# A change to a kernel

A Trainium2 kernel in raw Bass. Each change is traced through the code before it is run; then its result is given, and at the end why.

## The inputs

From the reference program:

~~~python
kernel_name = 'mk_flamingo_gated_d2_seqx_r8_c51c4e'
~~~

The reference program's inputs, by name, type and shape:

~~~text
x: float32 [8, 128, 512]
ctx_4096: float32 [8, 128, 512]
g_xattn: float32 [2]
g_ffn: float32 [2]
L0_xattn_Wq: float32 [512, 4096]
L0_xattn_Wk: float32 [512, 1024]
L0_xattn_Wv: float32 [512, 1024]
L0_xattn_Wo: float32 [4096, 512]
L0_xattn_q_norm_w: float32 [128]
L0_xattn_k_norm_w: float32 [128]
L0_ffn_A: float32 [8, 16, 512]
L0_ffn_B: float32 [8, 512, 16]
L0_ffn_Wr: float32 [8, 512]
L0_ffn_br: float32 [8]
L1_xattn_Wq: float32 [1536, 512]
L1_xattn_Wk: float32 [384, 512]
L1_xattn_Wv: float32 [384, 512]
L1_xattn_Wo: float32 [512, 1536]
L1_ffn_W_gate: float16 [1792, 512]
L1_ffn_W_up: float16 [1792, 512]
L1_ffn_W_down: float16 [512, 1792]
~~~

## The kernel

This version passes the check below. Parts that the changes do not touch are left out, as marked.

~~~python
from contextlib import ExitStack
import concourse.bass as bass
from concourse import mybir
F32 = mybir.dt.float32
F32R = mybir.dt.float32r
F16 = mybir.dt.float16
BF16 = mybir.dt.bfloat16
ALU = mybir.AluOpType
ACT = mybir.ActivationFunctionType
AX = mybir.AxisListType
P = 128
BATCH, SEQ, D = 8, 128, 512
KC = D // P
NT = BATCH
TOK = BATCH * SEQ
NH = 4
HALF = 4 * SEQ
KV = 2 * SEQ
VS = 4
LN_EPS = 1e-5
RMS_EPS = 1e-6
EXPERTS, RANK = 8, 16
LW = P + EXPERTS
LORA_GAIN = EXPERTS * 2.0
FF = 1792
MT = FF // P
MD = 8
XS = 2.0 ** 11
NORM2 = 2.0 ** -30
QC = 2.0 ** -15
VC = 2.0 ** -15.5
PSCALE = 2.0 ** 14
QSCALE = 2.0 ** 15
TINY = 1e-24
C_SUM = 9
class Layer:
    def __init__(self, groups, head_dim, first0, name):
        self.groups, self.hd, self.first0, self.name = groups, head_dim, first0, name
        self.qw = NH * head_dim
        self.kvw = 2 * head_dim
        self.oc = self.qw // P
L0 = Layer(8, 128, 0, "a")
L1 = Layer(4, 96, 8, "c")
N0 = L0.groups * NT
N = N0 + L1.groups * NT
GROUPS = L0.groups + L1.groups
def layer_of(n):
    return L0 if n < N0 else L1
def place(n):
    first = N0 - 2 * NT
    if first <= n < N0:
        return L0.groups - 2 + (n - first) % 2, (n - first) // 2
    return divmod(n, NT)
def layer_of_group(g):
    return L0 if g < L0.groups else L1
def o_blocks(g):
    return 4 * g if g <= L0.groups else 4 * L0.groups + 3 * (g - L0.groups)
def projected(n):
    if n - 1 < N0:
        return n - 1 if n >= 1 else None
    return n - 2 if n - 2 >= N0 else None
ROWS0 = 4
SETS = ((0, 1), (1, 3), (3, NT))
def set_of(t):
    return 0 if t < 1 else 1 if t < 3 else 2
def beside(n):
    def tile(t):
        return t if 0 <= t < NT else None
    def second(m):
        return tile(m // 2) if m % 2 == 0 else None
    first = N0 - 2 * NT + 3
    return (tile(n + 4) if n + 4 >= 4 and n < 4 else None, second(n - first), second(n - first - 1),
            second(n - first - 2), tile(n - (N - NT) - 3))
def set_of_group(g):
    if g < L0.groups - 2:
        return g % 2
    return 2 if g == L0.groups - 2 else (g + 1) % 2
def last_step(g):
    return max(n for n in range(N) if place(n)[0] == g)
def owner_before(g):
    return max((h for h in range(g) if set_of_group(h) == set_of_group(g)), default=None)
# ... lines 82 to 100 left out
def turned_by_dma(k, t):
    return k in (1, 2) or k == 0 and t >= ROWS0
# ... lines 103 to 117 left out
def build(nc, a):
    with ExitStack() as ctx:
        def sb(name, n, dt=F32):
            return ctx.enter_context(nc.sbuf_tensor(name, [P, n], dt))
        def sem(name):
            return ctx.enter_context(nc.semaphore(name))
        def chunks(ap, n):
            return ap.rearrange("p (k n) -> p k n", k=n)
        def pair(name, n):
            return tuple(sb(f"{name}_{which}", n, F16)[:, :] for which in ("hi", "lo"))
        NS = len(SETS)
        down_at = []
        def sb_at(name, n, dt=F32):
            down_at.append((nc.sbuf_base + 31) // 32 * 32)
            return sb(name, n, dt)
# ... lines 133 to 174 left out
        kn = sb("kn", KV)
        xn = [sb(f"xn{i}", D)[:, :] for i in range(2)]
        xt = chunks(sb("x", NT * D)[:, :], NT)
        junk = sb("junk", 6 * P, BF16)
        k_weight, q_weight = sb("k_weight", P)[:, :], sb("q_weight", P)[:, :]
        lora_act = [sb(f"lora_act{i}", P)[:, :] for i in range(2)]
        hT = [tuple(sb(f"hT{i}_{w}", D, F32R)[:, :] for w in ("hi", "lo")) for i in range(2)]
# ... lines 182 to 187 left out
        def down_w(m):
            return (down_first[:, m, :] if m < 4 else down_rest[0][:, m - 4, :] if m < 8
                    else down_rest[1][:, m - 8, :] if m < 10 else down_rest[2][:, m - 10, :])
# ... lines 191 to 206 left out
        cs, ics, cs2 = sb("cs", NS), sb("ics", NS), sb("cs2", NS)
        alpha = chunks(sb("alpha", 2 * NS)[:, :], 2)
        kb = sb("kb", 2 * NS)
        iu, iu_s = sb("iu", NS), sb("iu_s", NS)
# ... lines 211 to 213 left out
        es, ty = chunks(sb("es", 3 * NS)[:, :], 3), chunks(sb("ty", 3 * NS)[:, :], 3)
        ksum, kvar, kr = sb("ksum", 4), sb("kvar", 4), sb("kr", 4)
        qsum, qvar, rq = sb("qsum", 2 * NH), sb("qvar", 2 * NH), sb("rq", 4 * NH)
        mx, nb, sums, sums_in, rs = (sb(name, NH) for name in ("mx", "nb", "sums", "sums_in", "rs"))
        lg, lmx, lsum, lrs = sb("lg", 2 * EXPERTS), sb("lmx", 2), sb("lsum", 2), sb("lrs", 2)
        l_inv, tg_lora = sb("l_inv", 1), sb("tg_lora", 2)
        bank = [ctx.enter_context(nc.psum_tensor(f"bank{i}", [P, 512], F32)) for i in range(8)]
        SUMS = 3 * P
        def norm_bank(k, t):
            return bank[2 if k == 0 and t == 0 else 4 if k == 3 and t >= NT - 2 else 3]
        def kv_bank(n):
            return bank[5 if n in (1, 3) else 7]
        def q_bank(n):
            return bank[4 if n == 1 else 6]
        def xn_slot(k, t):
            return k - 1 if k in (1, 2) else t % 2
        def rows_slot(k):
            return n_rows[1 if k == 2 else 0]
        def rows_before(k, t):
            return t - ROWS0 if k == 0 else t
        def norm_ready(engine, k, t):
            if turned_by_dma(k, t):
                engine.wait_ge(norm[k].moved, 16 * (rows_before(k, t) + 1))
            else:
                engine.wait_ge(norm[k].lo, t + 1)
# ... lines 239 to 258 left out
        kv_done, q_done, s_done, pv_done, y_done = (sem(f"{n}_done") for n in ("kv", "q", "s", "pv", "y"))
        ksq_done, kvar_done, kr_done = sem("ksq_done"), sem("kvar_done"), sem("kr_done")
        vhi_done, vlo_done, kn_done = sem("vhi_done"), sem("vlo_done"), sem("kn_done")
        khi_done, klo_done, kturned = sem("khi_done"), sem("klo_done"), sem("kturned")
        qhi_done, qlo_done, qturned = sem("qhi_done"), sem("qlo_done"), sem("qturned")
        qsq_done, qvar_done, rq_done = sem("qsq_done"), sem("qvar_done"), sem("rq_done")
# ... lines 265 to 279 left out
        def q_src(g):
            L = layer_of_group(g)
            w = a["wq_" + L.name].rearrange("(k p) n -> p k n", p=P)
            return w[:, :, bass.ds((g - L.first0) * L.qw, L.qw)]
        def kv_src(g):
            L = layer_of_group(g)
            w = a["wkv_" + L.name].rearrange("(k p) n -> p k n", p=P)
            return w[:, :, bass.ds((g - L.first0) * L.kvw, L.kvw)]
        def o_src(g):
            L = layer_of_group(g)
            w = a["wo_" + L.name].rearrange("(n p) m -> p n m", p=P)
            return w[:, bass.ds((g - L.first0) * L.oc, L.oc), :]
        def q_cols(g, k):
            w = layer_of_group(g).qw
            return slice(k * w, (k + 1) * w)
        def kv_cols(g, k):
            w = layer_of_group(g).kvw
            return slice(k * w, (k + 1) * w)
        def kv_part(w, g, j):
            L = layer_of_group(g)
            return chunks(w[:, 0:KC * L.kvw], KC)[:, :, j * L.hd:(j + 1) * L.hd]
        def group_pair(s, g):
            return s[:, 2 * (g % 3):2 * (g % 3) + 2]
        def lora_part(w, j):
            return chunks(w, KC)[:, :, 0:P] if j == 0 else chunks(w, KC)[:, :, P:LW]
        def in_step(kind, stage, n):
            found = [g for g in range(1, GROUPS) if making(kind, g)[stage] == n]
            return found[0] if found else None
        def weight_chunks(n):
            if n == 0:
                return [("o", 0, j) for j in range(4)]
            return [(kind, g, j) for kind in ("kv", "q", "o") for g in range(1, GROUPS)
                    for j, at in enumerate(making(kind, g)[3]) if at == n]
# ... lines 313 to 315 left out
        def _(sp):
# ... lines 317 to 319 left out
            def load_x(i, tiles):
                sp.dma_start(xt[:, tiles, :], x_src[:, tiles, :]).then_inc(in_x[i], 16)
            def load_context(i):
                cols = slice(SETS[i][0] * P, SETS[i][1] * P)
                sp.dma_start(craw[:, :, cols], ctx_src[:, :, cols]).then_inc(in_ctx[i], 16)
            def load_q(g):
                L = layer_of_group(g)
                sp.wait_ge(wq_done, KC * g)
                sp.dma_start(chunks(raw_q[:, 0:KC * L.qw], KC), q_src(g)).then_inc(in_q, 16)
            def load_kv(g):
                L = layer_of_group(g)
                sp.wait_ge(wkv_done, 2 * g)
                sp.dma_start(chunks(raw_kv[:, 0:KC * L.kvw], KC), kv_src(g)).then_inc(in_kv, 16)
            def load_o(g):
                L = layer_of_group(g)
                if g >= 1:
                    sp.wait_ge(wo_done, o_blocks(g))
                sp.dma_start(chunks(raw_o[:, 0:L.oc * D], L.oc), o_src(g)).then_inc(in_o, 16)
            def turn(n, i):
                sp.wait_ge(plo_done, NH * n + 2 * i + 2)
                if n >= 2:
                    sp.wait_ge(pv_done, n - 1)
                sp.dma_start_transpose(turned_in[:, n % 2, i], halves[:, i, :]).then_inc(pturned[i], 16)
            def turn_q(n):
                sp.wait_ge(qlo_done, n + 1)
                if n >= 2:
                    sp.wait_ge(s_done, 2 * (n - 1))
                sp.dma_start_transpose(q_half[n % 2], q_rows[:, :]).then_inc(qturned, 16)
            def turn_k(n):
                sp.wait_ge(klo_done, n + 1)
                if n >= 2:
                    sp.wait_ge(s_done, 2 * (n - 1))
                sp.dma_start_transpose(k_half[n % 2], k_rows[:, :]).then_inc(kturned, 16)
            def turn_norm(k, t):
                sp.wait_ge(norm[k].row_lo, rows_before(k, t) + 1)
                sp.dma_start_transpose(xT_all[:, :, t * P:(t + 1) * P], rows_slot(k)).then_inc(norm[k].moved, 16)
            def move_o(n):
                sp.wait_ge(olo_done, n + 1)
                o, rest = oT[n % 2], P - L1.hd
                for c in range(L1.oc):
                    sp.dma_start(o[L1.hd:P, :, c, :], o[rest * c:rest * (c + 1), :, L1.oc, :]).then_inc(omoved[n % 2], 16)
            def step(n):
                S, T = n + 1, n + 3
                norm0, norm1, lora, norm2, norm3 = beside(n)
                if n - 1 >= N0:
                    move_o(n - 1)
                if norm0 is not None and n > 0:
# ... lines 367 to 388 left out
            for half, done in enumerate((in_q_first, in_q)):
                k = slice(2 * half, 2 * half + 2)
                sp.dma_start(chunks(raw_q, KC)[:, k, :], q_src(0)[:, k, :]).then_inc(done, 16)
            for w, name in ((q_weight, "q_norm_w"), (k_weight, "k_norm_w")):
                sp.dma_start(w, a[name].partition_broadcast(P)).then_inc(in_norm_w, 16)
            load_context(1)
# ... lines 395 to 424 left out
        def _(pe):
            def mm3(out, w, m, start=False, stop=False):
                pe.matmul(out, w[0], m[0], start=start, stop=False)
                pe.matmul(out, w[0], m[1], start=False, stop=False)
                return pe.matmul(out, w[1], m[0], start=False, stop=stop)
            def cols(w, sl):
                return w[0][:, sl], w[1][:, sl]
            def tile_of(src, k, t):
                return tuple(w[:, k, t * P:(t + 1) * P] for w in src)
            def awake(n):
                for _ in range(n):
                    pe.transpose(bank[4][:, 0:P], ident[:, :], ident[:, :])
            def norm_turn(k, t):
                pe.wait_ge(norm[k].xn, t + 1)
                if k == 0 and t >= 3:
                    pe.wait_ge(norm[0].lo, t)
                if k == 3 and 1 <= t < NT - 2:
                    pe.wait_ge(norm[3].lo, t)
                if k == 3 and t == NT - 2:
                    pe.wait_ge(olo_done, N)
                if k == 3 and t == NT - 1:
                    pe.wait_ge(norm[3].lo, t)
                for c in range(KC):
                    last = pe.transpose(norm_bank(k, t)[:, c * P:(c + 1) * P], xn[xn_slot(k, t)][:, c * P:(c + 1) * P],
                                        ident[:, :])
                last.then_inc(norm[k].turned, 1)
            def kv_proj(n, sources=(0, 1), first=True, last=True):
                L, (g, t) = layer_of(n), place(n)
                if n >= 2 and first:
                    pe.wait_ge(kn_done, 2 * (n - 1) if n <= 4 else 2 * n)
                if t == 0 and first:
                    pe.wait_ge(wkv_done, 2 * g + 2)
                for i in sources:
                    if n < NT and i == 0:
                        pe.wait_ge(ctx_lo, t + 1)
                    if n < NT and i == 1:
                        norm_ready(pe, 0, t)
                    if i == 1 and N0 <= n < N0 + NT:
                        norm_ready(pe, 2, t)
                    out = kv_bank(n)[:, i * L.kvw:(i + 1) * L.kvw]
                    for k in range(KC):
                        done = mm3(out, tile_of((cT, xT)[i], k, t), cols(wkv[set_of_group(g)], kv_cols(g, k)), start=k == 0,
                                   stop=k == KC - 1)
                if last:
                    done.then_inc(kv_done, 1)
            def q_proj(n):
                L, (g, t) = layer_of(n), place(n)
                if n >= 2:
                    before = 1 if n == 2 else n
                    pe.wait_ge(qlo_done, before)
                    if before <= N0:
                        pe.wait_ge(qsq_done, NH * before)
                if n < NT:
                    norm_ready(pe, 0, t)
                if N0 <= n < N0 + NT:
                    norm_ready(pe, 2, t)
                for k in range(KC):
# ... lines 482 to 486 left out
            def scores(n):
                L = layer_of(n)
                pe.wait_ge(kturned, 16 * (n + 1))
                pe.wait_ge(qturned, 16 * (n + 1))
                if n >= 1:
                    pe.wait_ge(exp_done, NH * n)
                for h in range(NH):
                    q = [q_half[n % 2][0:L.hd, c * NH + h, :] for c in range(2)]
                    k = [k_half[n % 2][0:L.hd, 2 * c:2 * c + 2, :].rearrange("p s q -> p (s q)") for c in range(2)]
                    last = mm3(bank[h // 2][:, (h % 2) * KV:(h % 2 + 1) * KV], q, k, start=True, stop=True)
                    if h % 2:
                        last.then_inc(s_done, 1)
            def values(n):
                L = layer_of(n)
# ... lines 501 to 507 left out
                for kt in range(2):
                    last = mm3(bank[4][0:L.hd, :], [w[:, kt, 0:L.hd] for w in v[n % VS]],
                               [turned_out[:, n % 2, c, kt] for c in range(2)], start=kt == 0, stop=kt == 1)
                last.then_inc(pv_done, 1)
            def project(n):
                L, (g, t) = layer_of(n), place(n)
                pe.wait_ge(olo_done, n + 1)
                if L is L1:
                    pe.wait_ge(omoved[n % 2], 16 * L1.oc * ((n - N0) // 2 + 1))
                if n == 0:
                    pe.wait_ge(kn_done, 8)
                if n >= 1:
                    pe.wait_ge(yadd_done, n)
# ... lines 521 to 526 left out
            def sum_squares(out, first, n):
                for i in range(n):
                    last = pe.matmul(out, ones[:, :], ssq[:, first + i:first + i + 1], start=i == 0, stop=i == n - 1)
                return last
# ... lines 531 to 551 left out
            def lora_project(t):
                norm_ready(pe, 1, t)
                pe.wait_ge(lw_done, 3)
                for k in range(KC):
                    last = mm3(bank[2][:, 0:LW], tile_of(xT, k, t), [w[:, k * LW:(k + 1) * LW] for w in lw],
                               start=k == 0, stop=k == KC - 1)
                last.then_inc(lora_proj, 1)
            def lora_turn(t):
                pe.wait_ge(lora_scaled, t + 1)
                pe.transpose(bank[2][:, 0:P], lora_act[t % 2], ident[:, :]).then_inc(lora_turned, 1)
            def lora_project_out(t):
                pe.wait_ge(lora_lo, t + 1)
                if t >= 1:
                    pe.wait_ge(lora_added, t)
                mm3(bank[3][:, :], tT[t % 2], lb, start=True, stop=True).then_inc(lora_out, 1)
            def step(n):
                S, T, Y = n + 1, n + 3, projected(n)
# ... lines 569 to 696 left out
        def _(act):
            def copy(out, in_, scale=1.0):
                return act.activation(out, in_, ACT.Copy, scale=scale)
            def squares(out, in_, total, scale=1.0):
                return act.activation(out, in_, ACT.Square, scale=scale, accum_out=total)
            def norm_hi(k, t):
                act.wait_ge(norm[k].turned, t + 1)
                copy(xT[0][:, :, t * P:(t + 1) * P], chunks(norm_bank(k, t)[:, :], KC)).then_inc(norm[k].hi, 1)
            def norm_row_hi(k, t):
                act.wait_ge(norm[k].xn, t + 1)
                if t >= 1:
                    act.wait_ge(norm[k].moved, 16 * t)
                copy(rows_slot(k)[:, 0:D], xn[xn_slot(k, t)]).then_inc(norm[k].row_hi, 1)
            def square_context(i):
                cols = slice(SETS[i][0] * P, SETS[i][1] * P)
                act.wait_ge(in_ctx[i], 16)
                squares(cT[1][:, :, cols], craw[:, :, cols], ssq[:, C_SUM + i:C_SUM + i + 1]).then_inc(ssq_c, 1)
            def context_hi(t):
                i = set_of(t)
                act.wait_ge(cs_done, i + 1)
                copy(cT[0][:, :, t * P:(t + 1) * P], craw[:, :, t * P:(t + 1) * P], cs[:, i:i + 1]).then_inc(ctx_hi, 1)
            def square_kv(g):
                act.wait_ge(in_kv, 16 * (g + 1))
                if owner_before(g) is not None:
                    act.wait_ge(kv_done, last_step(owner_before(g)) + 1)
                if set_of_group(g) == 2:
                    act.wait_ge(lw_done, 3)
                for j in range(2):
                    squares(kv_part(wkv[set_of_group(g)][1], g, j), kv_part(raw_kv, g, j), ssq[:, j:j + 1]).then_inc(ssq_kv, 1)
            def square_q(g, half):
                w = KC // 2 * layer_of_group(g).qw
                sl = slice(half * w, (half + 1) * w)
                if g == 0 and half == 0:
                    act.wait_ge(in_q_first, 16)
                else:
                    act.wait_ge(in_q, 16 * (g + 1))
                if owner_before(g) is not None:
                    act.wait_ge(q_done, last_step(owner_before(g)) + 1)
                squares(wq[set_of_group(g)][1][:, sl], raw_q[:, sl], ssq[:, 2 + half:3 + half]).then_inc(ssq_q, 1)
            def square_o(g, half):
                sl = slice(half * 2 * D, min(2 * half + 2, layer_of_group(g).oc) * D)
                act.wait_ge(in_o, 16 * (g + 1))
                if owner_before(g) is not None:
                    act.wait_ge(y_done, last_step(owner_before(g)) + 1)
                squares(wo[set_of_group(g)][1][:, sl], raw_o[:, sl], ssq[:, 4 + half:5 + half]).then_inc(ssq_o, 1)
            def square_lora():
                act.wait_ge(in_lora, 32)
                for j in range(2):
                    squares(lora_part(lw[1], j), lora_part(raw_lw, j), ssq[:, 6 + j:7 + j]).then_inc(ssq_l, 1)
                squares(lb[1], raw_lb, ssq[:, 8:9]).then_inc(ssq_l, 1)
            def k_squares(n):
                act.wait_ge(kv_done, n + 1)
                if 1 <= n <= 3:
                    act.wait_ge(ksq_done, 2 * n)
                for i in range(2):
                    c = 2 * (n % 2) + i
                    squares(junk[:, i * P:(i + 1) * P], kv_bank(n)[:, i * L0.kvw:i * L0.kvw + L0.hd], ksum[:, c:c + 1]).then_inc(ksq_done, 1)
            def v_hi(n):
                L, c = layer_of(n), set_of(place(n)[1])
                act.wait_ge(kv_done, n + 1)
                act.wait_ge(alpha_done, 2 * c + 2)
                for i in range(2):
                    copy(v[n % VS][0][:, i, 0:L.hd], kv_bank(n)[:, i * L.kvw + L.hd:(i + 1) * L.kvw],
                         alpha[:, i, c:c + 1]).then_inc(vhi_done, 1)
            def q_hi(n):
                L = layer_of(n)
                act.wait_ge(q_done, n + 1)
                if n >= 1:
                    act.wait_ge(qturned, 16 * n)
                copy(q_piece[:, 0, :, 0:L.hd], chunks(q_bank(n)[:, 0:L.qw], NH), QC).then_inc(qhi_done, 1)
            def q_squares(n):
                act.wait_ge(q_done, n + 1)
                if n <= 1:
                    act.wait_ge(qlo_done, n + 1)
                if 1 <= n <= 3:
                    act.wait_ge(qsq_done, NH * n)
                for h in range(NH):
                    c = NH * (n % 2) + h
                    squares(junk[:, (2 + h) * P:(3 + h) * P], q_bank(n)[:, h * P:(h + 1) * P], qsum[:, c:c + 1], QC).then_inc(qsq_done, 1)
            def exps(n, i):
                act.wait_ge(nb_done, 2 * n + i + 1)
                for h in (2 * i, 2 * i + 1):
                    c, s = NH * (n % 4) + h, set_of(place(n)[1])
                    scale = rq[:, c:c + 1] if n < N0 else es[:, place(n)[0] % 3, s:s + 1]
                    act.activation(probs[:, h, :], bank[h // 2][:, (h % 2) * KV:(h % 2 + 1) * KV], ACT.Exp,
                                   bias=nb[:, h:h + 1], scale=scale, accum_out=sums[:, h:h + 1]).then_inc(exp_done, 1)
            def probs_high(n, i):
                act.wait_ge(rs_done, n + 1)
                if n >= 1:
                    act.wait_ge(pturned[i], 16 * n)
                for h in range(2):
                    m = 2 * i + h
                    copy(piece[:, i, 0, :, h, :], chunks(probs[:, m, :], 2), rs[:, m:m + 1]).then_inc(phi_done, 1)
            def o_hi(n):
                L = layer_of(n)
                act.wait_ge(pv_done, n + 1)
                if n >= 2:
                    act.wait_ge(y_done, n - 1)
                copy(oT[n % 2][0:L.hd, 0], chunks(bank[4][0:L.hd, :], NH), 1.0 / PSCALE).then_inc(ohi_done, 1)
            def lora_act_hi(t):
                act.wait_ge(lora_turned, t + 1)
                copy(tT[t % 2][0], bank[2][:, 0:P]).then_inc(lora_hi, 1)
            def router_exp(t):
                l8 = lg[:, (t % 2) * EXPERTS:(t % 2 + 1) * EXPERTS]
                act.wait_ge(lora_max, t + 1)
                act.activation(l8, l8, ACT.Exp, bias=lmx[:, t % 2:t % 2 + 1],
                               accum_out=lsum[:, t % 2:t % 2 + 1]).then_inc(lora_exp, 1)
            def weight_hi(kind, g, j):
                if kind == "q":
                    act.wait_ge(scale_q, g + 1)
                    sl = q_cols(g, j)
                    copy(wq[set_of_group(g)][0][:, sl], raw_q[:, sl], group_pair(s_q, g)[:, 0:1]).then_inc(wq_hi, 1)
                elif kind == "kv":
                    act.wait_ge(scale_kv, 2 * g + 2)
                    copy(kv_part(wkv[set_of_group(g)][0], g, j), kv_part(raw_kv, g, j), group_pair((s_k, s_v)[j], g)[:, 0:1]
                         ).then_inc(wkv_hi, 1)
                else:
                    act.wait_ge(scale_o, g + 1)
                    sl = slice(j * D, (j + 1) * D)
                    copy(wo[set_of_group(g)][0][:, sl], raw_o[:, sl], group_pair(s_o, g)[:, 0:1]).then_inc(wo_hi, 1)
            def step(n):
                S, T = n + 1, n + 3
                norm0, norm1, lora, norm2, norm3 = beside(n)
                if n >= 1:
                    o_hi(n - 1)
                g = in_step("kv", 1, n)
                if g is not None:
                    square_kv(g)
                g = in_step("q", 1, n)
                if g is not None:
                    square_q(g, 0)
                    square_q(g, 1)
                g = in_step("o", 1, n)
                if g is not None:
                    square_o(g, 0)
                    square_o(g, 1)
                if n == 20:
                    square_lora()
                if norm0 is not None:
                    context_hi(norm0)
                if T < N0:
                    k_squares(T)
                if T < N:
                    v_hi(T)
                if norm2 is not None:
                    norm_row_hi(2, norm2)
                if norm1 is not None:
                    norm_row_hi(1, norm1)
                if lora is not None:
                    router_exp(lora)
                if S < N:
                    exps(S, 0)
                    exps(S, 1)
                if T < N:
                    q_hi(T)
                if T < N0:
                    q_squares(T)
                if norm3 is not None:
                    norm_hi(3, norm3)
                if S < N:
                    probs_high(S, 0)
                if lora is not None:
                    lora_act_hi(lora)
                if S < N:
                    probs_high(S, 1)
                for chunk in weight_chunks(n):
                    weight_hi(*chunk)
            square_kv(0)
            norm_hi(0, 0)
# ... lines 866 to 903 left out
            def sigmoid(n):
                act.wait_ge(ff_gate, n + 1)
                if n >= 2:
                    act.wait_ge(ff_lo, n - 1)
                act.activation(hidden[n % 2], bank[6 if n < 3 else 4 + n % 2][:, :], ACT.Sigmoid, scale=1.0 / XS
                               ).then_inc(ff_sig, 1)
            def hidden_hi(n):
                act.wait_ge(ff_hidden, n + 1)
                copy(hT[n % 2][0], hidden[n % 2]).then_inc(ff_hi, 1)
            o_hi(N - 4)
            exps(N - 2, 0)
# ... lines 915 to 942 left out
        def _(dve):
            def low(out, in_, hi):
                return dve.tensor_tensor(out, in_, hi, ALU.subtract)
            def scaled_low(out, in_, scale, hi):
                return dve.scalar_tensor_tensor(out, in_, scale, hi, ALU.mult, ALU.subtract)
            def norm_stats(k, t):
                if k == 0:
                    dve.wait_ge(in_x[0 if t < 2 else 1 if t < 4 else 2], 16)
                elif k == 1:
                    dve.wait_ge(yadd_done, N0 - 2 * NT + 2 * t + 2)
                elif k == 2:
                    dve.wait_ge(lora_added, t + 1)
                else:
                    dve.wait_ge(yadd_done, N - NT + t + 1)
                dve.bn_stats(stats[:, 6 * t:6 * t + 6], xt[:, t, :]).then_inc(norm[k].stats, 1)
                dve.wait_ge(norm[k].stats, t + 1)
                dve.bn_aggr(moments[:, 2 * t:2 * t + 2], stats[:, 6 * t:6 * t + 6]).then_inc(norm[k].moments, 1)
            def norm_scale(k, t):
                dve.wait_ge(norm[k].rstd, t + 1)
                if k in (1, 2) and t >= 1:
                    dve.wait_ge(norm[k].row_lo, rows_before(k, t))
                if k in (0, 3) and t >= 2 and turned_by_dma(k, t - 2):
                    dve.wait_ge(norm[k].row_lo, rows_before(k, t - 2) + 1)
                if k in (0, 3) and t >= 2 and not turned_by_dma(k, t - 2):
                    dve.wait_ge(norm[k].turned, t - 1)
                dve.tensor_scalar(xn[xn_slot(k, t)], xt[:, t, :], moments[:, 2 * t:2 * t + 1], rstd[:, t:t + 1],
                                  ALU.subtract, ALU.mult).then_inc(norm[k].xn, 1)
            def norm_low(k, t):
                sl = slice(t * P, (t + 1) * P)
                dve.wait_ge(norm[k].hi, t + 1)
                low(xT[1][:, :, sl], chunks(norm_bank(k, t)[:, :], KC), xT[0][:, :, sl]).then_inc(norm[k].lo, 1)
            def context_low(t):
                sl = slice(t * P, (t + 1) * P)
                dve.wait_ge(ctx_hi, t + 1)
                scaled_low(cT[1][:, :, sl], craw[:, :, sl], cs[:, set_of(t):set_of(t) + 1], cT[0][:, :, sl]).then_inc(ctx_lo, 1)
            def mean_square(out, total):
                return dve.tensor_scalar(out, total, TINY, NORM2, ALU.max, ALU.mult)
# ... lines 980 to 985 left out
                    dve.wait_ge(sum_kv, g + 1)
                    mean_square(nrm[:, 0:2], total[:, SUMS:SUMS + 2]).then_inc(nrm_kv, 1)
                g = in_step("q", 2, n)
                if g is not None:
                    dve.wait_ge(sum_q, g + 1)
                    mean_square(nrm[:, 2:3], total[:, SUMS + 2:SUMS + 3]).then_inc(nrm_q, 1)
                g = in_step("o", 2, n)
                if g is not None:
                    dve.wait_ge(sum_o, g + 1)
                    mean_square(nrm[:, 3:4], total[:, SUMS + 3:SUMS + 4]).then_inc(nrm_o, 1)
                if n == 21:
                    dve.wait_ge(sum_l, 1)
                    mean_square(nrm[:, 4:7], total[:, SUMS + 4:SUMS + 7]).then_inc(nrm_l, 1)
            def context_norm(i, total):
                dve.wait_ge(sum_c, i + 1)
                mean_square(nrm_c[:, i:i + 1], total).then_inc(nrm_ctx, 1)
            def alphas(i):
                c = slice(i, i + 1)
                dve.wait_ge(ics_done, i + 1)
                dve.tensor_scalar(alpha[:, 0, c], ics[:, c], XS * VC, VC, ALU.mult, ALU.min).then_inc(alpha_done, 1)
                dve.tensor_scalar(alpha[:, 1, c], cs[:, c], VC / XS, VC, ALU.mult, ALU.min).then_inc(alpha_done, 1)
            def v_low(n):
                L, c = layer_of(n), set_of(place(n)[1])
                dve.wait_ge(vhi_done, 2 * n + 2)
                for i in range(2):
                    scaled_low(v[n % VS][1][:, i, 0:L.hd], kv_bank(n)[:, i * L.kvw + L.hd:(i + 1) * L.kvw],
                               alpha[:, i, c:c + 1], v[n % VS][0][:, i, 0:L.hd]).then_inc(vlo_done, 1)
            def k_rows_scaled(n):
                L, s = layer_of(n), set_of(place(n)[1])
                if L is L0:
                    dve.wait_ge(kr_done, n + 1)
                if n >= 1:
                    dve.wait_ge(klo_done, n)
                for i in range(2):
                    out, rows = kn[:, i * L.hd:(i + 1) * L.hd], kv_bank(n)[:, i * L.kvw:i * L.kvw + L.hd]
                    if L is L0:
                        c = 2 * (n % 2) + i
                        dve.scalar_tensor_tensor(out, rows, kr[:, c:c + 1], k_weight, ALU.mult, ALU.mult
                                                 ).then_inc(kn_done, 1)
                    else:
                        dve.tensor_scalar(out, rows, alpha[:, i, s:s + 1], None, ALU.mult).then_inc(kn_done, 1)
            def q_low(n):
                L = layer_of(n)
                dve.wait_ge(qhi_done, n + 1)
                if L is L0 and n > 1:
                    dve.wait_ge(qsq_done, NH * n + NH)
                scaled_low(q_piece[:, 1, :, 0:L.hd], chunks(q_bank(n)[:, 0:L.qw], NH), QC, q_piece[:, 0, :, 0:L.hd]
                           ).then_inc(qlo_done, 1)
            def row_max(n, i):
                dve.wait_ge(s_done, 2 * n + i + 1)
                pr = slice(2 * i, 2 * i + 2)
                dve.tensor_reduce(mx[:, pr], chunks(bank[i][:, :], 2), AX.X, ALU.max, negate=True).then_inc(mx_done, 1)
                dve.wait_ge(mx_done, 2 * n + i + 1)
                if n < N0:
                    c = NH * (n % 4) + 2 * i
                    dve.wait_ge(rq_done, n + 1)
                    dve.tensor_tensor(nb[:, pr], mx[:, pr], rq[:, c:c + 2], ALU.mult).then_inc(nb_done, 1)
                else:
                    g, s = place(n)[0], set_of(place(n)[1])
                    dve.wait_ge(es_done, g - L0.groups + 1)
                    dve.tensor_scalar(nb[:, pr], mx[:, pr], es[:, g % 3, s:s + 1], None, ALU.mult).then_inc(nb_done, 1)
            def rows_inverse(n):
                dve.wait_ge(exp_done, NH * n + NH)
                dve.tensor_scalar(sums_in[:, :], sums[:, :], 1.0 / PSCALE, None, ALU.mult).then_inc(sc_done, 1)
                dve.wait_ge(sc_done, n + 1)
                dve.reciprocal(rs[:, :], sums_in[:, :]).then_inc(rs_done, 1)
            def probs_low(n, i):
                dve.wait_ge(rs_done, n + 1)
                for h in range(2):
                    m = 2 * i + h
                    dve.wait_ge(phi_done, NH * n + m + 1)
                    scaled_low(piece[:, i, 1, :, h, :], chunks(probs[:, m, :], 2), rs[:, m:m + 1],
                               piece[:, i, 0, :, h, :]).then_inc(plo_done, 1)
            def o_low(n):
                L = layer_of(n)
                dve.wait_ge(ohi_done, n + 1)
                o = oT[n % 2][0:L.hd]
                scaled_low(o[:, 1], chunks(bank[4][0:L.hd, :], NH), 1.0 / PSCALE, o[:, 0]).then_inc(olo_done, 1)
            def y_add(n):
                g, t = place(n)
                dve.wait_ge(y_done, n + 1)
                dve.wait_ge(ty_done, g + 1)
                dve.scalar_tensor_tensor(xt[:, t, :], bank[5][:, :], ty[:, g % 3, set_of(t):set_of(t) + 1], xt[:, t, :],
                                         ALU.mult, ALU.add).then_inc(yadd_done, 1)
            def router_logits(t):
                l8 = lg[:, (t % 2) * EXPERTS:(t % 2 + 1) * EXPERTS]
                dve.wait_ge(lora_proj, t + 1)
                dve.wait_ge(in_bias, 16)
                dve.wait_ge(tg_lora_done, 3)
                dve.scalar_tensor_tensor(l8, bank[2][:, P:LW], l_inv[:, 0:1], bias_r[:, :], ALU.mult, ALU.add
                                         ).then_inc(lora_logits, 1)
                dve.wait_ge(lora_logits, t + 1)
                dve.tensor_reduce(lmx[:, t % 2:t % 2 + 1], l8, AX.X, ALU.max, negate=True).then_inc(lora_max, 1)
            def lora_scale(t):
                l8 = lg[:, (t % 2) * EXPERTS:(t % 2 + 1) * EXPERTS]
                dve.wait_ge(lora_exp, t + 1)
                dve.reciprocal(lrs[:, t % 2:t % 2 + 1], lsum[:, t % 2:t % 2 + 1]).then_inc(lora_rsum, 1)
                dve.wait_ge(lora_rsum, t + 1)
                dve.tensor_scalar(l8, l8, lrs[:, t % 2:t % 2 + 1], QC, ALU.mult, ALU.mult).then_inc(lora_prob, 1)
                dve.wait_ge(lora_prob, t + 1)
                dve.tensor_tensor(lora_act[t % 2].rearrange("p (h r) -> p h r", h=EXPERTS),
                                  bank[2][:, 0:P].rearrange("p (h r) -> p h r", h=EXPERTS),
                                  l8.rearrange("p (h r) -> p h r", r=1).to_broadcast([P, EXPERTS, RANK]),
                                  ALU.mult).then_inc(lora_scaled, 1)
            def lora_low(t):
                dve.wait_ge(lora_hi, t + 1)
                low(tT[t % 2][1], bank[2][:, 0:P], tT[t % 2][0]).then_inc(lora_lo, 1)
            def lora_add(t):
                dve.wait_ge(lora_out, t + 1)
                dve.scalar_tensor_tensor(xt[:, t, :], bank[3][:, :], tg_lora[:, 1:2], xt[:, t, :],
                                         ALU.mult, ALU.add).then_inc(lora_added, 1)
# ... lines 1097 to 1111 left out
            def step(n):
                S, T, Y = n + 1, n + 3, projected(n)
                norm0, norm1, lora, norm2, norm3 = beside(n)
                next0, next1, _, _, next3 = beside(n + 1)
                if n >= 1:
                    o_low(n - 1)
                if norm0 is not None:
                    context_low(norm0)
                if norm1 is not None:
                    norm_scale(1, norm1)
                if lora is not None:
                    norms_of_step(n)
                    router_logits(lora)
                if norm2 is not None:
                    norm_scale(2, norm2)
                if norm3 is not None:
                    norm_scale(3, norm3)
                if S < N:
                    row_max(S, 0)
                if lora is None:
                    norms_of_step(n)
                if lora is not None:
                    lora_scale(lora)
                if S < N:
                    row_max(S, 1)
                if T < N:
                    v_low(T)
                    k_rows_scaled(T)
                if S < N:
                    rows_inverse(S)
                if T < N:
                    q_low(T)
                if norm3 is not None:
                    norm_low(3, norm3)
                if S < N:
                    probs_low(S, 0)
                if lora is not None:
                    lora_low(lora)
                if S < N:
                    probs_low(S, 1)
                if Y is not None:
                    y_add(Y)
                if next0 is not None:
                    norm_stats(0, next0)
                    norm_scale(0, next0)
                if next1 is not None:
                    norm_stats(1, next1)
                if next3 is not None:
                    norm_stats(3, next3)
                for chunk in weight_chunks(n):
                    weight_low(*chunk)
                if lora is not None:
# ... lines 1164 to 1178 left out
            dve.wait_ge(in_norm_w, 32)
            dve.tensor_tensor(k_weight, q_weight, k_weight, ALU.mult).then_inc(scalars, 1)
            dve.wait_ge(scalars, 1)
            dve.scalar_tensor_tensor(q_weight, k_weight, -1.0, k_weight, ALU.mult, ALU.max).then_inc(scalars, 1)
            dve.wait_ge(scalars, 2)
            dve.tensor_reduce(w_max[:, 0:1], q_weight, AX.X, ALU.max).then_inc(scalars, 1)
# ... lines 1185 to 1196 left out
            dve.wait_ge(scalars, 5)
            dve.tensor_scalar(k_weight, k_weight, w_max[:, 2:3], QSCALE, ALU.mult, ALU.mult).then_inc(scalars, 1)
            dve.scalar_tensor_tensor(rqc[:, :], w_max[:, 2:3], QSCALE ** 2 / L0.hd, w_max[:, 2:3], ALU.mult, ALU.mult
                                     ).then_inc(scalars, 1)
            q_low(0)
# ... lines 1202 to 1245 left out
            def gated(n):
                dve.wait_ge(ff_sig, n + 1)
                dve.tensor_tensor(hidden[n % 2], bank[6 if n < 3 else 4 + n % 2][:, :], hidden[n % 2], ALU.mult
                                  ).then_inc(ff_gated, 1)
            def hide(n):
                dve.wait_ge(ff_gated, n + 1)
                dve.wait_ge(ff_up, n + 1)
                dve.tensor_tensor(hidden[n % 2], bank[7 if n < 3 else 6 + n % 2][:, :], hidden[n % 2], ALU.mult
                                  ).then_inc(ff_hidden, 1)
            def hidden_lo(n):
                dve.wait_ge(ff_hi, n + 1)
                low(hT[n % 2][1], hidden[n % 2], hT[n % 2][0].bitcast(F32)).then_inc(ff_lo, 1)
            def ff_add(t):
                dve.wait_ge(ff_down, t + 1)
                dve.wait_ge(scalars, 8)
                dve.scalar_tensor_tensor(xt[:, t, :], bank[t % 4][:, :], tg[:, 3:4], xt[:, t, :], ALU.mult, ALU.add
                                         ).then_inc(ff_added, 1)
# ... lines 1263 to 1320 left out
        def _(pool):
            def power(out, in_, half):
                return pool.tensor_tensor(out, in_, half, ALU.pow)
            def norm_rstd(k, t):
                pool.wait_ge(norm[k].moments, t + 1)
                pool.tensor_scalar(var_e[:, t:t + 1], moments[:, 2 * t + 1:2 * t + 2], LN_EPS, XS ** -2, ALU.add, ALU.mult
                                   ).then_inc(norm[k].vareps, 1)
                pool.wait_ge(norm[k].vareps, t + 1)
                power(rstd[:, t:t + 1], var_e[:, t:t + 1], half_neg[:, 0:1]).then_inc(norm[k].rstd, 1)
            def norm_rows(k, t):
                rows, before = rows_slot(k), rows_before(k, t)
                pool.wait_ge(norm[k].xn, t + 1)
                if before >= 1:
                    pool.wait_ge(norm[k].moved, 16 * before)
                if k == 0:
                    pool.tensor_copy(rows[:, 0:D], xn[xn_slot(k, t)]).then_inc(norm[k].row_hi, 1)
                pool.wait_ge(norm[k].row_hi, before + 1)
                pool.tensor_tensor(rows[:, D:2 * D], xn[xn_slot(k, t)], rows[:, 0:D], ALU.subtract
                                   ).then_inc(norm[k].row_lo, 1)
            def k_norm(n):
                g, t = place(n)
                c, e = slice(2 * (n % 2), 2 * (n % 2) + 2), 2 * set_of(t)
                pool.wait_ge(ksq_done, 2 * n + 2)
                pool.wait_ge(ek_done, set_of(t) + 1 if g == 0 else g + NS)
                pool.tensor_tensor(kvar[:, c], ksum[:, c], ek[:, g % 3, e:e + 2], ALU.add).then_inc(kvar_done, 1)
                pool.wait_ge(kvar_done, n + 1)
                power(kr[:, c], kvar[:, c], half_neg[:, 0:2]).then_inc(kr_done, 1)
            def k_pieces(n):
                L = layer_of(n)
                pool.wait_ge(kn_done, 2 * n + 2)
                if n >= 1:
                    pool.wait_ge(kturned, 16 * n)
                rows = chunks(kn[:, 0:2 * L.hd], 2)
                pool.tensor_copy(k_piece[:, 0, :, 0:L.hd], rows).then_inc(khi_done, 1)
                pool.wait_ge(khi_done, n + 1)
                pool.tensor_tensor(k_piece[:, 1, :, 0:L.hd], rows, k_piece[:, 0, :, 0:L.hd], ALU.subtract
                                   ).then_inc(klo_done, 1)
            def q_norm(n):
                g = place(n)[0]
                c = slice(NH * (n % 2), NH * (n % 2) + NH)
                pool.wait_ge(qsq_done, NH * n + NH)
                pool.wait_ge(eq_done, g + 1)
                pool.wait_ge(scalars, 7)
                pool.tensor_scalar(qvar[:, c], qsum[:, c], eq[:, g % 3:g % 3 + 1], rqc[:, 0:1], ALU.add, ALU.mult
                                   ).then_inc(qvar_done, 1)
                pool.wait_ge(qvar_done, n + 1)
                power(rq[:, NH * (n % 4):NH * (n % 4) + NH], qvar[:, c], half_neg[:, 0:NH]).then_inc(rq_done, 1)
            def scale_pair(out, mean):
                return power(out, mean.to_broadcast([P, 2]), both_half[:, :])
            def k_eps(g, first, last):
                s = group_pair(s_k, g)[:, 0:1]
                cols = slice(2 * first, 2 * last)
                pool.tensor_scalar(ek[:, g % 3, cols], kb[:, cols], s, s, ALU.mult, ALU.mult).then_inc(ek_done, 1)
            def kv_scale(g):
                pool.wait_ge(nrm_kv, g + 1)
                for j, s in enumerate((s_k, s_v)):
                    scale_pair(group_pair(s, g), nrm[:, j:j + 1]).then_inc(scale_kv, 1)
                pool.wait_ge(scale_kv, 2 * g + 2)
                if 0 < g < L0.groups:
                    pool.wait_ge(kb_done, NS)
                    k_eps(g, 0, NS)
            def q_scale(g):
                pool.wait_ge(nrm_q, g + 1)
                scale_pair(group_pair(s_q, g), nrm[:, 2:3]).then_inc(scale_q, 1)
                pool.wait_ge(scale_q, g + 1)
                s, inverse = group_pair(s_q, g)[:, 0:1], group_pair(s_q, g)[:, 1:2]
                if g < L0.groups:
                    pool.tensor_scalar(eq[:, g % 3:g % 3 + 1], s, s, RMS_EPS * L0.hd * (QC * XS) ** 2, ALU.mult, ALU.mult
                                       ).then_inc(eq_done, 1)
                else:
                    pool.tensor_scalar(es[:, g % 3, :], iu_s[:, :], inverse, group_pair(s_k, g)[:, 1:2],
                                       ALU.mult, ALU.mult).then_inc(es_done, 1)
            def o_scale(g):
                pool.wait_ge(nrm_o, g + 1)
                scale_pair(group_pair(s_o, g), nrm[:, 3:4]).then_inc(scale_o, 1)
                pool.wait_ge(scale_o, g + 1)
                if g == 0:
                    pool.wait_ge(iu_tanh_done, 2)
                pool.tensor_scalar(ty[:, g % 3, :], iu_tanh[:, 0 if g < L0.groups else 1, :],
                                   group_pair(s_v, g)[:, 1:2], group_pair(s_o, g)[:, 1:2], ALU.mult, ALU.mult
                                   ).then_inc(ty_done, 1)
            def split(raw, out, s, scaled, count, done):
                hi, lo = out
                pool.tensor_scalar(hi, raw, s, None, ALU.mult)
                pool.tensor_scalar(raw, raw, s, None, ALU.mult).then_inc(scaled, 1)
                pool.wait_ge(scaled, count)
                pool.tensor_tensor(lo, raw, hi, ALU.subtract).then_inc(done, 1)
            def context_scale(i):
                c = slice(i, i + 1)
                pool.wait_ge(nrm_ctx, i + 1)
                power(cs[:, c], nrm_c[:, c], half_neg[:, 0:1]).then_inc(cs_done, 1)
                power(ics[:, c], nrm_c[:, c], half_pos[:, 0:1]).then_inc(ics_done, 1)
                pool.wait_ge(cs_done, i + 1)
                pool.tensor_tensor(cs2[:, c], cs[:, c], cs[:, c], ALU.mult).then_inc(cs2_done, 1)
                pool.wait_ge(cs2_done, i + 1)
                pool.tensor_scalar(kb[:, 2 * i:2 * i + 1], cs2[:, c], RMS_EPS * L0.hd, None, ALU.mult
                                   ).then_inc(kb_done, 1)
                pool.wait_ge(kb_done, i + 1)
                k_eps(0, i, i + 1)
            def output_factors():
                pool.wait_ge(ics_done, NS)
                pool.tensor_scalar(iu[:, :], ics[:, :], 1.0 / VC, 1.0 / (VC * XS), ALU.mult, ALU.max).then_inc(iu_done, 1)
                pool.wait_ge(iu_done, 1)
                pool.wait_ge(tanh_done, 1)
                for i in range(2):
                    pool.tensor_scalar(iu_tanh[:, i, :], iu[:, :], tg[:, i:i + 1], None, ALU.mult
                                       ).then_inc(iu_tanh_done, 1)
                pool.tensor_scalar(iu_s[:, :], iu[:, :], 1.0 / (QC * XS * L1.hd ** 0.5), None, ALU.mult
                                   ).then_inc(iu_done, 1)
            def lora_scales():
                pool.wait_ge(nrm_l, 1)
                for i, s in enumerate((s_l, s_r, s_b)):
                    scale_pair(s[:, :], nrm[:, 4 + i:5 + i]).then_inc(scale_l, 1)
                pool.wait_ge(scale_l, 3)
                pool.wait_ge(tanh_done, 1)
                pool.tensor_scalar(l_inv[:, :], s_r[:, 1:2], 1.0 / XS, None, ALU.mult).then_inc(tg_lora_done, 1)
                pool.tensor_scalar(tg_lora[:, 0:1], tg[:, 2:3], s_l[:, 1:2], LORA_GAIN / (XS * QC), ALU.mult, ALU.mult
                                   ).then_inc(tg_lora_done, 1)
                pool.wait_ge(tg_lora_done, 2)
                pool.tensor_scalar(tg_lora[:, 1:2], tg_lora[:, 0:1], s_b[:, 1:2], None, ALU.mult
                                   ).then_inc(tg_lora_done, 1)
            down_src = a["down_t"].rearrange("(m p) n -> p m n", p=P)
            def step(n):
                S, T = n + 1, n + 3
# ... lines 1445 to 1495 left out
            pool.memset(both_half[:, 1:2], 0.5).then_inc(consts, 1)
            pool.memset(kb[:, :], XS * XS * RMS_EPS * L0.hd).then_inc(consts, 1)
            norm_rstd(0, 0)
            norm_rstd(0, 1)
# ... lines 1500 to 1528 left out
def kernel(**inputs):
# ... lines 1530 to 1534 left out
    def by_group(L, wk, wv):
        k, v = (w.reshape(D, L.groups, L.hd) for w in (wk, wv))
        return _np.concatenate([k, v], axis=2).reshape(D, L.groups * L.kvw)
# ... lines 1538 to 1555 left out
    for name, v in laid.items():
        v = _np.ascontiguousarray(v)
        arrays[f"in_{name}"] = v
        args[name] = nc.dram_tensor(f"in_{name}", v.shape, _mybir.dt.from_np(v.dtype), kind="ExternalInput").ap()
    args["out"] = nc.dram_tensor("out_0", (TOK, D), _mybir.dt.float32, kind="ExternalOutput").ap()
# ... lines 1561 to 1564 left out
~~~

## The check

Each version is built for the chip and then run in the instruction-level simulator with its race detector on. The run must end, and the outputs must be finite and agree with the reference within bounds. A version can fail by a data race, a semaphore race, a deadlock, NaN or inf, wrong values, a read of memory that it has not written, or a refusal by the build. The simulator fills memory that was never written with NaN and refuses most reads of bytes that still belong to an earlier tile.

## Change 1, to the kernel above

~~~diff
--- before.py
+++ after.py
@@ -452,6 +452,8 @@
                 L, (g, t) = layer_of(n), place(n)
                 if n >= 2 and first:
                     pe.wait_ge(kn_done, 2 * (n - 1) if n <= 4 else 2 * n)
+                    if n > N0:
+                        pe.wait_ge(vlo_done, 2 * n)
                 if t == 0 and first:
                     pe.wait_ge(wkv_done, 2 * g + 2)
                 for i in sources:
@@ -758,6 +760,12 @@
                 for i in range(2):
                     copy(v[n % VS][0][:, i, 0:L.hd], kv_bank(n)[:, i * L.kvw + L.hd:(i + 1) * L.kvw],
                          alpha[:, i, c:c + 1]).then_inc(vhi_done, 1)
+            def k_scaled(n):
+                c = set_of(place(n)[1])
+                act.wait_ge(klo_done, n)
+                for i in range(2):
+                    copy(kn[:, i * L1.hd:(i + 1) * L1.hd], kv_bank(n)[:, i * L1.kvw:i * L1.kvw + L1.hd],
+                         alpha[:, i, c:c + 1]).then_inc(kn_done, 1)
             def q_hi(n):
                 L = layer_of(n)
                 act.wait_ge(q_done, n + 1)
@@ -838,6 +846,8 @@
                     k_squares(T)
                 if T < N:
                     v_hi(T)
+                if N0 <= T < N:
+                    k_scaled(T)
                 if norm2 is not None:
                     norm_row_hi(2, norm2)
                 if norm1 is not None:
@@ -1011,19 +1021,13 @@
                     scaled_low(v[n % VS][1][:, i, 0:L.hd], kv_bank(n)[:, i * L.kvw + L.hd:(i + 1) * L.kvw],
                                alpha[:, i, c:c + 1], v[n % VS][0][:, i, 0:L.hd]).then_inc(vlo_done, 1)
             def k_rows_scaled(n):
-                L, s = layer_of(n), set_of(place(n)[1])
-                if L is L0:
-                    dve.wait_ge(kr_done, n + 1)
+                dve.wait_ge(kr_done, n + 1)
                 if n >= 1:
                     dve.wait_ge(klo_done, n)
                 for i in range(2):
-                    out, rows = kn[:, i * L.hd:(i + 1) * L.hd], kv_bank(n)[:, i * L.kvw:i * L.kvw + L.hd]
-                    if L is L0:
-                        c = 2 * (n % 2) + i
-                        dve.scalar_tensor_tensor(out, rows, kr[:, c:c + 1], k_weight, ALU.mult, ALU.mult
-                                                 ).then_inc(kn_done, 1)
-                    else:
-                        dve.tensor_scalar(out, rows, alpha[:, i, s:s + 1], None, ALU.mult).then_inc(kn_done, 1)
+                    c = 2 * (n % 2) + i
+                    dve.scalar_tensor_tensor(kn[:, i * P:(i + 1) * P], kv_bank(n)[:, i * L0.kvw:i * L0.kvw + P],
+                                             kr[:, c:c + 1], k_weight, ALU.mult, ALU.mult).then_inc(kn_done, 1)
             def q_low(n):
                 L = layer_of(n)
                 dve.wait_ge(qhi_done, n + 1)
@@ -1136,6 +1140,7 @@
                     row_max(S, 1)
                 if T < N:
                     v_low(T)
+                if T < N0:
                     k_rows_scaled(T)
                 if S < N:
                     rows_inverse(S)
~~~

### Trace

1. Hunks in order.
 - PE `kv_proj`: for `n > N0` adds `vlo_done >= 2 * n` beside the `kn_done` wait. This guards the overwrite of `kv_bank(n)`.
 - ACT: new `k_scaled(n)`, two copies from `kv_bank(n)` to `kn` with scale `alpha`, each incrementing `kn_done`, after `klo_done >= n`.
 - ACT `step`: `k_scaled(T)` is called right after `v_hi(T)` for `N0 <= T < N`.
 - DVE `k_rows_scaled`: the L1 branch is removed, and L0 keeps its operands with `P` written for `L.hd`.
 - DVE `step`: `k_rows_scaled(T)` runs only for `T < N0`.

2. Numbers. `N0 = 8*8 = 64`, `N = 64 + 4*8 = 96`. L1 has `hd = 96`, `kvw = 192`. For n >= 64, `kv_bank(n)` is `bank[7]`. Its four column ranges are K 0:96, V 96:192, K 192:288 and V 288:384, all inside one 2 KiB bank, on all 128 partitions.

3. Does the L0 rewrite alter anything? `L0.hd` is 128 and equals `P`, so `kn[:, i * P:(i + 1) * P]` and the bank slice are the same bytes. The waits `kr_done` and `klo_done` stay. With the guard `T < N0` it runs for n = 0..63 (the calls before the loop are partly left out), so the L0 rows are the same as before.

4. Is `kn_done` still a sound count now that two engines increment it? DVE gives 2 per step for n = 0..63, reaching 128. The first ACT call is n = 64 and waits `klo_done >= 64`, which needs `k_pieces(63)`, which itself did `pool.wait_ge(kn_done, 2 * n + 2)` = 128. So every DVE increment precedes ACT's first. ACT then goes to 130, and for n = 95 to 192. A wait at 2n+2 is met by one set of increments only, so no semaphore race appears here.

5. Is `kn` overwritten while still read? `k_pieces(n-1)` on the Pool engine is the reader, and its last instruction increments `klo_done` to n. ACT waits for n. For n = 64 that is 64, for n = 80 it is 80, for n = 95 it is 95. `k_pieces` issues its subtract only after `khi_done`, so `klo_done` covers both reads of `kn`. The order holds.

6. Are the operands legal? ACT reads fp32 PSUM with a `[P, 1]` scale, the form `v_hi` already uses, and writes fp32 SBUF. `alpha[:, i, c:c + 1]` is guarded by `act.wait_ge(alpha_done, 2 * c + 2)` in the preceding `v_hi(T)` on the same queue. The value is the same product as the removed `tensor_scalar`.

7. Can ACT stall for ever at `klo_done >= T`? At step n, T = n+3. `k_pieces(T-1)` needs `kn_done >= 2T`, given one step earlier, and `kturned >= 16*(T-1)`, hence `turn_k(T-2)`. That needs `s_done >= 2*(T-3)`, which is scores(n-1). For n = 61, T = 64: `turn_k(62)` needs `s_done >= 122`, scores up to 60. ACT served those steps earlier, since exps(S) at step n is for n+1. No cycle is visible in printed lines. The bodies of the PE and Pool `step` are left out.

8. Does PE overwrite bank 7 under a reader? Formerly DVE did `v_low` and then K rows, so `kn_done` implied `vlo_done`. Now they part. For n = 65 PE waits `kn_done >= 130` and `vlo_done >= 130`, so both readers of n = 64 have finished. For n = 64 the reader of 63 is still the old DVE order under `kn_done >= 128`. For n = 95 both counts are 190. The write side is closed, and the bound `n > N0` is exact.

9. Who reads bank 7 beside whom? ACT runs `v_hi(64)`, whose second copy brings `vhi_done` to 130, then `k_scaled(64)`, whose wait is `act.wait_ge(klo_done, n)`. DVE runs `v_low(64)` behind `dve.wait_ge(vhi_done, 2 * n + 2)` = 130. Once `vhi_done` is 130 both are released: DVE reads `bank[7][:, 96:192]` and 288:384 while ACT reads 0:96 and 192:288 of the same bank and quadrants. Does anything order the pair?
 - `klo_done >= 64` speaks of step 63's Pool work, not of `v_low(64)`.
 - `v_low` does not wait on `kn_done`, and `vlo_done` is waited on by PE in the new line, not by ACT in `k_scaled`.
 - ACT cannot be shown to be always later or earlier: `v_low(T)` comes on DVE after `row_max(S, 1)`, while `k_scaled(T)` precedes `exps(S, 0)` on ACT, with no semaphore between the two.

10. Is a read against a read harmless? The Trainium skill's PSUM page says that any pairing of two different engines on one bank and quadrant at once raises `PSUM_COLLISION`, a ScalarE read with a VectorE read included, even at disjoint columns, and that the readers mostly get wrong data. The columns being disjoint therefore does not help.

 The kernel's other pairs are serialised in just this way. `q_low` waits `qsq_done, NH * n + NH` for L0 with n > 1, and `q_squares` waits `qlo_done` for n <= 1. Both only read `q_bank`, and these waits keep ACT and DVE apart in it. Before the change the L1 K rows had that protection by DVE's own queue order behind `v_low`. The move to ACT dropped it.

11. How often is it exposed? At T = 64, 80 and 95 the wait lists are the same, so all 32 L1 steps carry the unordered pair. The only chance of a harmless schedule is timing, and an order detector does not depend on that.

12. Other places: `k_scaled` lies between `v_hi` and `norm_row_hi` on ACT, and those touch `rows_slot` and `xn`, not bank 7. Later users of bank 7 in the feed-forward part are in `gate_up`, which is left out.

13. Weighing: the counts, `kn` reuse, operands and PE's overwrite all close. What stays open is ACT `k_scaled(n)` against DVE `v_low(n)`, both reading `bank[7]` after `vhi_done`, with no wait between them, first at n = 64. The forecast is a PSUM bank conflict between two unordered accesses, a data race. A pass would need the checker to ignore two readers of one bank.

Verdict before the run: it fails with a data race (chance of passing: 12 in 100).

### Result

The version failed with a data race.

~~~text
PsumBankConflict: PSUM bank conflict (core 0): DVE READ(bank7) and the earlier Activation READ(bank7) both use PSUM bank 7, partitions 0-31, and nothing orders them: the earlier instruction is Activation instruction #1318 and engine DVE is only synchronized with Activation instructions through #1316.
Prior Instruction I-12528 : ACT Activation out=[dt.float32@kn_set+96:[[256, 128], [1, 96]]] in=[dt.float32@bank7_set+192:[[512, 128], [1, 96]], 0, dt.float32@alpha_set+3:[[6, 128], [1, 1]], 0] func=ActivationFunctionType.Copy  update:S[kn_done]++1
Current Instruction I-16653 : DVE TensorScalarPtr wait:S[vhi_done]>=130 out=[dt.float16@v0_lo_set:[[256, 128], [1, 96]]] in=[dt.float32@bank7_set+96:[[512, 128], [1, 96]], dt.float32@alpha_set:[[6, 128], [1, 1]], dt.float16@v0_hi_set:[[256, 128], [1, 96]]] op0=AluOpType.mult reverse0=False op1=AluOpType.subtract reverse1=False apply_transpose=False is_tensor_scalar_addr=False is_scalar_tensor_tensor=True is_tensor_tensor_scan=False negate_second_output=False  update:S[vlo_done]++1
~~~

## Trying a fix

Steps 9 and 10 found it: I-12528 is `k_scaled(64)`'s second copy, bank7+192, and I-16653 is `v_low(64)`, waiting only `vhi_done` 130. Waiting `vlo_done` restores the old order; moving the call behind `exps` avoids `lora_scale` waiting for a blocked `router_exp`.

~~~diff
--- before.py
+++ after.py
@@ -764,4 +764,5 @@
                 c = set_of(place(n)[1])
                 act.wait_ge(klo_done, n)
+                act.wait_ge(vlo_done, 2 * n + 2)
                 for i in range(2):
                     copy(kn[:, i * L1.hd:(i + 1) * L1.hd], kv_bank(n)[:, i * L1.kvw:i * L1.kvw + L1.hd],
@@ -847,6 +848,4 @@
                 if T < N:
                     v_hi(T)
-                if N0 <= T < N:
-                    k_scaled(T)
                 if norm2 is not None:
                     norm_row_hi(2, norm2)
@@ -858,4 +857,6 @@
                     exps(S, 0)
                     exps(S, 1)
+                if N0 <= T < N:
+                    k_scaled(T)
                 if T < N:
                     q_hi(T)
~~~

Both `v_low` reads now precede both ACT copies, so `kn_done` again implies `vlo_done`, which also suits left-out users of bank 7. The new risk is a deadlock. On DVE, `v_low(T)` needs `router_exp` at most from this ACT step's middle, already issued, and `exps(S, 1)` needs only `row_max(S, 1)`, which precedes `v_low(T)`. The left-out PE and Pool orders keep some doubt, but a pass is likely. Chance of passing: 86 in 100.

The patched version passed the check.

The run confirms that the conflict is gone and that the moved call does not deadlock, though not on a chip. The patch cures the fault. It gives up the early overlap: `k_scaled(T)`, and `q_hi(T)` behind it, now follow `v_low(T)`. PE's added `vlo_done` wait is thereby implied by `kn_done`. That the order "suits left-out users of bank 7" is a guess, and no hunk was tested alone.

## Why change 1 failed

The rule, from the Trainium skill's PSUM page, goes by bank and quadrant, and reads against reads count. In the original kernel `v_low` and the K rows shared DVE's queue, and `vhi_done` kept ACT's `v_hi` away.

On a chip. The harm comes whenever the two reads overlap: `PSUM_COLLISION` and mostly wrong data. That overlap was not run on a chip.

The trace in hindsight. The forecast was right. Step 9 decided it, and step 10 supplied the rule that two readers conflict.

Step 9, "Once `vhi_done` is 130 both are released": false for ACT. `k_scaled(64)` waits for `klo_done >= 64`, and only its queue place puts it after `v_hi(64)`.

Step 11, "all 32 L1 steps carry the unordered pair": false for T = 65, 67 and 69. At n = 62, 64 and 66 `lora` is not None. `router_exp(lora)` then follows `k_scaled(T)` on ACT, and `lora_scale(lora)` waits for `lora_exp` before `v_low(T)` on DVE, so the copies come before the reads there. Step 9's "with no semaphore between the two" fails at the same three steps and holds at T = 64, the step reported.

Step 12, "Later users of bank 7 in the feed-forward part are in `gate_up`, which is left out": `hide` is printed and reads `bank[7 if n < 3 else 6 + n % 2]`. The same step says of `v_hi` and `norm_row_hi` that "those touch `rows_slot` and `xn`, not bank 7": false for `v_hi`, which reads `kv_bank(n)`, bank 7 for these steps. It is harmless because it shares ACT's queue with `k_scaled` and `v_low` waits for `vhi_done`.

Step 8, "The write side is closed": shown for `kv_proj` only, since the waits of the feed-forward writers of bank 7 are left out.

The counts in steps 4, 5, 7 and 8 recompute correctly. Step 7 rested partly on left-out PE and Pool `step` bodies. The patched version calls `k_scaled` later, so its pass does not test the absence of a deadlock at the first place. The last step's doubt, whether the checker ignores two readers, is settled: it does not.

To carry over. When a PSUM read moves to another engine, list every access, read or write, that another engine makes to that bank and quadrant, disjoint columns included, and find the semaphore waits that order each one against the moved read.
